# A change to a kernel

A Trainium2 kernel in raw Bass for eight cores. Each change is traced through the code before it is run; then its result is given, and at the end why.

## The inputs

From the reference program:

~~~python
kernel_name = 'mk_sandwich_d1_jaxref_2048_db4f90'
def setup_inputs(seed: int = 0):
    np.random.seed(seed)
    _w = jnp.asarray
    def _L0_attn_setup():
        import jax, jax.numpy as jnp
        import numpy as np
        N_HEADS = 32
        N_KV_HEADS = 8
        ROPE_THETA = 10000.0
        def _rope(x):
            B, S, H, D = x.shape
            inv_freq = 1.0 / ROPE_THETA ** (jnp.arange(0, D, 2, dtype=jnp.float32) / D)
            ang = jnp.arange(S, dtype=jnp.float32)[:, None] * inv_freq[None, :]
            cos = jnp.cos(ang)[None, :, None, :].astype(x.dtype)
            sin = jnp.sin(ang)[None, :, None, :].astype(x.dtype)
            x1 = x[..., 0::2]
            x2 = x[..., 1::2]
            r1 = x1 * cos - x2 * sin
            r2 = x1 * sin + x2 * cos
            return jnp.stack([r1, r2], axis=-1).reshape(B, S, H, D)
        key = jax.random.key(seed)
        ks = jax.random.split(key, 5)
        dim, kv_dim = (2048, 512)
        B, S = (2, 1024)
        s = 0.02
        return {'x': jax.random.normal(ks[0], (B, S, dim), dtype=jnp.float32), 'wq': jax.random.normal(ks[1], (dim, dim), dtype=jnp.float32) * s, 'wk': jax.random.normal(ks[2], (dim, kv_dim), dtype=jnp.float32) * s, 'wv': jax.random.normal(ks[3], (dim, kv_dim), dtype=jnp.float32) * s, 'wo': jax.random.normal(ks[4], (dim, dim), dtype=jnp.float32) * s}
    _L0_attn_in = _L0_attn_setup()
    def _L0_ffn_setup():
        import jax, jax.numpy as jnp
        import numpy as np
        @jax.custom_vjp
        def ste_sign(x):
            return jnp.sign(x)
        def _ste_fwd(x):
            return (jnp.sign(x), None)
        def _ste_bwd(_, g):
            return (g,)
        ste_sign.defvjp(_ste_fwd, _ste_bwd)
        D_MODEL = 2048
        D_HIDDEN = 8192
        key = jax.random.key(seed)
        k_x, k_up, k_dn = jax.random.split(key, 3)
        x = jax.random.normal(k_x, (2, 2048, D_MODEL), dtype=jnp.float32)
        up_weight = jax.random.normal(k_up, (D_HIDDEN, D_MODEL), dtype=jnp.float32) * 0.02
        down_weight = jax.random.normal(k_dn, (D_MODEL, D_HIDDEN), dtype=jnp.float32) * 0.02
        up_scale = jnp.ones((D_HIDDEN,), dtype=jnp.float32)
        down_scale = jnp.ones((D_MODEL,), dtype=jnp.float32)
        output_scale = jnp.ones((1,), dtype=jnp.float32)
        return {'x': x, 'up_weight': up_weight, 'down_weight': down_weight, 'up_scale': up_scale, 'down_scale': down_scale, 'output_scale': output_scale}
    _L0_ffn_in = _L0_ffn_setup()
    _d = {
        "L0_attn_x": _L0_attn_in["x"],
        "L0_attn_wq": _L0_attn_in["wq"],
        "L0_attn_wk": _L0_attn_in["wk"],
        "L0_attn_wv": _L0_attn_in["wv"],
        "L0_attn_wo": _L0_attn_in["wo"],
        "L0_ffn_up_weight": _L0_ffn_in["up_weight"],
        "L0_ffn_down_weight": _L0_ffn_in["down_weight"],
        "L0_ffn_up_scale": _L0_ffn_in["up_scale"],
        "L0_ffn_down_scale": _L0_ffn_in["down_scale"],
        "L0_ffn_output_scale": _L0_ffn_in["output_scale"],
    }
    _x0 = _d["L0_attn_x"]
    _d["L0_attn_x"] = jax.random.normal(jax.random.fold_in(jax.random.key(seed), 1), (2, 4096, 2048), dtype=_x0.dtype)
    del _x0
    return _d
~~~

## The kernel

This version passes the check below. Parts that the changes do not touch are left out, as marked.

~~~python
import numpy as np
from contextlib import ExitStack
import concourse.bass as bass
import concourse.mybir as mybir
from concourse.bass_utils import run_bass_kernel_spmd
F32 = mybir.dt.float32
BF16 = mybir.dt.bfloat16
AF = mybir.ActivationFunctionType
ALU = mybir.AluOpType
ENGINES = ("sync", "gpsimd", "tensor", "vector", "scalar")
KB = 1024
NT = 32
class Prog:
    def __init__(self, nc, block, stack):
        self.nc = nc
        self.block = block
        self.stack = stack
        self.buf = {e: [] for e in ENGINES}
        self.cnt = {}
        self.sems = {}
        self.seen = {e: {} for e in ENGINES}
    def sem(self, name):
        self.sems[name] = self.stack.enter_context(self.nc.semaphore(name))
        self.cnt[name] = 0
    def do(self, eng, fn, sig=None, inc=1):
        if sig is None:
            self.buf[eng].append(("op", fn, None, 0))
            return None
        self.cnt[sig] += inc
        self.buf[eng].append(("op", fn, sig, inc))
        return (sig, self.cnt[sig])
    def wait(self, eng, *toks):
        for tok in toks:
            if tok is None:
                continue
            sig, val = tok
            if val <= 0 or self.seen[eng].get(sig, 0) >= val:
                continue
            self.seen[eng][sig] = val
            self.buf[eng].append(("wait", sig, val))
    def now(self, sig):
        return (sig, self.cnt[sig])
    def v(self, fn):
        return self.do("vector", fn, "v")
    def s(self, fn):
        return self.do("scalar", fn, "s")
    def mm(self, out, lhsT, rhs, start, stop, sig=False):
        return self.do("tensor", lambda e: e.matmul(out, lhsT, rhs, start=start, stop=stop),
                       "t" if sig else None)
    def tr(self, out, in_, ident, sig=False):
        return self.do("tensor", lambda e: e.transpose(out, in_, ident), "t" if sig else None)
    def dma(self, eng, out, in_, sig):
        return self.do(eng, lambda e: e.dma_start(out=out, in_=in_), sig, 16)
    def flush(self):
# ... lines 55 to 70 left out
def build_nc():
    nc = bass.Bass("TRN2", target_bir_lowering=False)
    x = nc.dram_tensor("x", [4096, 2048], F32, kind="ExternalInput")
    wq = nc.dram_tensor("wq", [4 * 128, 8192], F32, kind="ExternalInput")
    wkv = nc.dram_tensor("wkv", [2 * 128, 8192], F32, kind="ExternalInput")
    wo = nc.dram_tensor("wo", [4 * 128, 8192], F32, kind="ExternalInput")
    upw = nc.dram_tensor("upw", [2048, 8192], F32, kind="ExternalInput")
    dnw = nc.dram_tensor("dnw", [2048, 8192], F32, kind="ExternalInput")
    ups = nc.dram_tensor("ups", [128, 64], F32, kind="ExternalInput")
    dns = nc.dram_tensor("dns", [1, 2048], F32, kind="ExternalInput")
    outsc = nc.dram_tensor("outsc", [1, 1], F32, kind="ExternalInput")
    csn = nc.dram_tensor("csn", [4096, 96], F32, kind="ExternalInput")
    ident = nc.dram_tensor("ident", [128, 128], F32, kind="ExternalInput")
    out = nc.dram_tensor("out", [1024, 2048], F32, kind="ExternalOutput")
    xr2sp = nc.dram_tensor("xr2sp", [1024, 2048], F32, kind="Internal")
    xsp = nc.dram_tensor("xsp", [24 * 128, 2048], BF16, kind="Internal")
    base = ((nc.sbuf_base + 63) // 64) * 64
    def at(name, kb, cols, dt, parts=128):
        return nc.alloc_sbuf_tensor_at(name, [parts, cols], dt, offset=base + int(kb * KB))
    stack = ExitStack()
    with stack, nc.Block() as block:
# ... lines 92 to 102 left out
        outs_sb = at("outs_sb", 0.625, 1, F32)
        bst = [at(f"bst{i}", 0.6875 + 0.125 * i, 24, F32) for i in range(2)]
        mv = [at(f"mv{i}", 0.9375 + 0.0625 * i, 8, F32) for i in range(2)]
        cs_own = at("cs_own", 1.0625, 8 * 96, F32)
        Z = 4.125
        KT = at("KT", Z, 4 * 4096, BF16)
        VT = at("VT", Z + 32, 4 * 32 * 192, BF16)
        xnT_own = at("xnT_own", Z + 80, 16 * 1024, BF16)
        aoT = [at(f"aoT{i}", Z + 128 + 16 * i, 16 * 512, BF16) for i in range(2)]
        QT = [[at(f"QT{h}{i}", Z + 160 + 8 * h + 4 * i, 4 * 512, BF16) for i in range(2)] for h in range(2)]
        wstg = [at(f"wstg{i}", Z + kb, 2048, F32) for i, kb in enumerate((184, 68, 160, 168))]
        wkv0 = at("wkv0", Z + 112, 16 * 512, BF16)
        wq0 = [at(f"wq0_{i}", Z + 128 + 16 * i, 16 * 512, BF16) for i in range(2)]
        xb = [at(f"xb{i}", Z + kb, 2048, F32) for i, kb in enumerate((16, 24, 184, 68))]
        xn = [at(f"xn{i}", Z + 176 + 4 * i, 2048, BF16) for i in range(2)]
        xnT_rg = [at(f"xnT_rg{i}", Z + 56 + 4 * i, 2048, BF16) for i in range(3)]
        rpS = [at(f"rpS{i}", Z + 192 + 2 * i, 512, F32) for i in range(2)]
        kS = [at(f"kS{i}", Z + 196 + 0.5 * i, 256, BF16) for i in range(2)]
        qS = [at(f"qS{i}", Z + 197 + i, 512, BF16) for i in range(2)]
        cs_rg = [at(f"cs_rg{i}", Z + 199 + 0.375 * i, 96, F32) for i in range(4)]
        wqA = at("wqA", Z + 112, 16 * 512, BF16)
        W2 = at("W2", Z + 176, 16 * 512, BF16)
        xnT_rl = [at(f"xnT_rl{i}", Z + 136 + 4 * i, 2048, BF16) for i in range(2)]
        rpF = [at(f"rpF{i}", Z + 152 + i, 256, F32) for i in range(2)]
        kvF = at("kvF", Z + 154, 512, F32)
        kqF = at("kqF", Z + 156, 1024, BF16)
        cs_f = [at(f"cs_f{i}", Z + 158 + 0.375 * i, 96, F32) for i in range(4)]
        NE = 4
        ex = [at(f"ex{i}", Z + 192 + 2 * i, 1024, BF16) for i in range(NE)]
        nsA = at("nsA", Z + 200, 512, F32)
        den = at("den", Z + 202, 256, F32)
        wo0 = at("wo0", Z + 80, 16 * 512, BF16)
        xn2T = [at("xn2Ta", Z + 96, 16 * 512, BF16), at("xn2Tb", Z + 32, 16 * 512, BF16)]
        yF = [at(f"yF{i}", Z + 112 + 8 * i, 2048, F32) for i in range(2)]
        xn2F = at("xn2F", Z + 160, 2048, BF16)
# ... lines 138 to 153 left out
        tpP = [ps0.enter_context(nc.psum_tensor(f"tpP{i}", [128, 1024], BF16)) for i in range(2)]
        kvP = [ps0.enter_context(nc.psum_tensor(f"kvP{i}", [128, 512], F32)) for i in range(2)]
        qP = [ps0.enter_context(nc.psum_tensor(f"qP{i}", [128, 512], F32)) for i in range(2)]
        ktP = ps0.enter_context(nc.psum_tensor("ktP", [128, 512], BF16))
        qtP = ps0.enter_context(nc.psum_tensor("qtP", [128, 512], BF16))
        t_eb = p.v(lambda e: e.memset(ebias[:], -20.0))
        t_eps = p.v(lambda e: e.memset(epsb[:], 1e-5))
        t_id = p.dma("gpsimd", id_bf[:], ident[:], "idl")
        t_ones = p.do("gpsimd", lambda e: e.memset(
            bass.AP(VT, 64, [[32 * 768, 128], [192, 64], [1, 64]]), 1.0), "g")
        t_x = [None] * NT
        xb_free = [None] * 4
        def load_x(t):
            if t >= NT:
                return
            p.wait("sync", xb_free[t % 4])
            t_x[t] = p.dma("sync", xb[t % 4][:], x[t * 128:(t + 1) * 128, :], "x%d" % (t % 4))
        def load_w(k):
            return p.dma("sync", wstg[k][:], wkv[0:128, k * 2048:(k + 1) * 2048], "sg%d" % k)
        def cast_w(k, t_l, eng):
            p.wait(eng, t_l)
# ... lines 175 to 186 left out
        t_xn = [None] * NT
# ... lines 188 to 205 left out
        def stats(t):
            if t >= NT:
                return
            b = t % 2
            p.wait("vector", t_x[t], bst_free[b])
            t_st = [p.v(lambda e, k=k: e.bn_stats(bst[b][:, k * 6:k * 6 + 6],
                                                  xb[t % 4][:, k * 512:(k + 1) * 512])) for k in range(4)]
            p.wait("vector", *t_st)
            t_ag[t] = p.v(lambda e: e.bn_aggr(mv[b][:, 0:2], bst[b][:]))
            p.wait("vector", t_ag[t])
            t_ng[t] = p.v(lambda e: e.tensor_scalar(mv[b][:, 5:6], mv[b][:, 0:1], -1.0, None, ALU.mult))
        def norm(t):
            if t >= NT:
                return
            b = t % 2
            ln_rstd(b, t_ag[t], t_ng[t])
            p.wait("scalar", t_x[t], xn_free[b])
            t_xn[t] = p.s(lambda e: e.activation(xn[b][:], xb[t % 4][:], AF.Identity,
                                                 bias=mv[b][:, 4:5], scale=mv[b][:, 3:4]))
            bst_free[b] = t_xn[t]
            xb_free[t % 4] = t_xn[t]
# ... lines 227 to 230 left out
        def turn(t):
            if t >= NT:
                return
            b = t % 2
            own = t < 8
            toks = []
            for h in range(2):
                p.wait("tensor", t_xn[t], tp_free[h], t_id)
                t_tp = None
                for j in range(8):
                    ic = h * 8 + j
                    t_tp = p.tr(tpP[h][:, j * 128:(j + 1) * 128], xn[b][:, ic * 128:(ic + 1) * 128],
                                id_bf[:], sig=(j == 7))
                xn_free[b] = t_tp
                if own:
                    dst = bass.AP(xnT_own, h * 8 * 1024 + t * 128, [[16 * 1024, 128], [1024, 8], [1, 128]])
                else:
                    dst = xnT_rg[t % 3][:, h * 1024:(h + 1) * 1024].rearrange("p (i c) -> p i c", c=128)
                p.wait("scalar", t_tp)
                if not own:
                    p.wait("scalar", rg_free[t % 3], t_xs[t - 3], *t_w0)
                tp_free[h] = p.s(lambda e, h=h, dst=dst: e.copy(
                    dst, tpP[h][:].rearrange("p (i c) -> p i c", c=128)))
                toks.append(tp_free[h])
            t_ev[t] = toks
        def spill(t):
            if 8 <= t < NT:
                p.wait("sync", *t_ev[t])
                t_xs[t] = p.dma("sync", xsp[(t - 8) * 128:(t - 7) * 128, :], xnT_rg[t % 3][:], "xs%d" % (t % 3))
        cs_free = [None] * 4
        rp_free = [None]
        def rope(src, n, cs, cso, dst, dst_free, rp, t_src, t_cs, at_=0):
            row = cs.shape[1]
            h = n // 64
            cosA = bass.AP(cs, cso, [[row, 128], [0, h], [1, 32], [0, 2]])
            sinA = bass.AP(cs, cso + 32, [[row, 128], [0, h], [2, 32], [1, 2]])
            col = src[1]
            swap = bass.AP(src[0], col + 1, [[512, 128], [64, h], [2, 32], [-1, 2]])
            p.wait("vector", t_src, t_cs, rp_free[0])
            p.v(lambda e: e.tensor_tensor(rp[0][:, 0:n].rearrange("p (h f q) -> p h f q", h=h, q=2),
                                          src[0][:, col:col + n].rearrange("p (h f q) -> p h f q", h=h, q=2),
                                          cosA, ALU.mult))
            t_b = p.v(lambda e: e.tensor_tensor(rp[1][:, 0:n].rearrange("p (h f q) -> p h f q", h=h, q=2),
                                                swap, sinA, ALU.mult))
            p.wait("vector", t_b, dst_free)
            rp_free[0] = p.v(lambda e: e.tensor_add(dst[:, at_:at_ + n], rp[0][:, 0:n], rp[1][:, 0:n]))
            return t_b, rp_free[0]
        def flip(src, n, dst, t_src, pool, pool_free):
            p.wait("tensor", t_src, pool_free)
            t_f = None
            for j in range(n // 128):
                t_f = p.tr(pool[:, j * 128:(j + 1) * 128], src[:, j * 128:(j + 1) * 128], id_bf[:],
                           sig=(j == n // 128 - 1))
            p.wait("vector", t_f)
            return t_f, p.v(lambda e: e.tensor_copy(dst, pool[:, 0:n].rearrange("p (j c) -> p j c", c=128)))
        def kt_dst(blk, t):
            return bass.AP(KT, blk * 8192 + t * 128, [[4 * 4096, 128], [4096, 2], [1, 128]])
        def vt_dst(blk, t):
            return bass.AP(VT, blk * 12288 + t * 192, [[32 * 768, 128], [6144, 2], [128, 2], [1, 64]])
        def qt_dst(b, t):
            return bass.AP(QT[t // 4][b % 2], (t % 4) * 128, [[4 * 512, 128], [512, 4], [1, 128]])
        t_kv = [None] * NT
        t_rk = [None] * NT
        kv_free = [[None, None], [None, None]]
        kS_free = [None, None]
# ... lines 296 to 299 left out
        def xnT_of(t, ic):
            if t < 8:
                return xnT_own[:, ic * 1024 + t * 128: ic * 1024 + t * 128 + 128]
            return xnT_rg[t % 3][:, ic * 128:(ic + 1) * 128]
        def kv_mm(t):
            b = t % 2
            p.wait("tensor", *kv_free[b])
            for ic in range(16):
                p.wait("tensor", t_ev[t][ic // 8], t_w0[ic // 4])
                t_kv[t] = p.mm(kvP[b][:], xnT_of(t, ic), wkv0[:, ic * 512:(ic + 1) * 512],
                               ic == 0, ic == 15, sig=(ic == 15))
            rg_free[t % 3] = t_kv[t]
        def kv_out(t):
            b = t % 2
            if t < 8:
                t_b, t_rk[t] = rope((kvP[b], 0), 256, cs_own, t * 96, kS[b], kS_free[b], rpS, t_kv[t], t_cso)
            else:
                t_b, t_rk[t] = rope((kvP[b], 0), 256, cs_rg[t % 4], 0, kS[b], kS_free[b], rpS, t_kv[t], t_csr[t])
                cs_free[t % 4] = t_b
            t_vt[0] = t_vt[1] = p.v(lambda e: e.tensor_copy(
                vt_dst(0, t), kvP[b][:, 256:512].rearrange("p (g a c) -> p g a c", g=2, a=2)))
            kv_free[b] = [t_b, t_vt[0]]
        def load_cs(t):
            if t < 8 or t >= NT:
                return
            p.wait("gpsimd", cs_free[t % 4])
            t_csr[t] = p.dma("gpsimd", cs_rg[t % 4][:], csn[t * 128:(t + 1) * 128, :], "cs%d" % (t % 4))
        def k_flip(t):
            kS_free[t % 2], kt_free[0] = flip(kS[t % 2], 256, kt_dst(0, t), t_rk[t], ktP, kt_free[0])
            t_kt[0] = t_kt[1] = kt_free[0]
        t_q0 = [None] * 16
        t_rq0 = [None] * 16
        q_free = [None, None]
        qS_free = [None, None]
        qt_free = [None]
        t_qt = {}
        def q0_mm(i):
            b, t = i // 8, i % 8
            p.wait("tensor", t_wq0[b], q_free[i % 2])
            for ic in range(16):
                t_q0[i] = p.mm(qP[i % 2][:], xnT_own[:, ic * 1024 + t * 128: ic * 1024 + t * 128 + 128],
                               wq0[b][:, ic * 512:(ic + 1) * 512], ic == 0, ic == 15, sig=(ic == 15))
        def q0_rope(i):
            q_free[i % 2], t_rq0[i] = rope((qP[i % 2], 0), 512, cs_own, (i % 8) * 96, qS[i % 2], qS_free[i % 2],
                                           rpS, t_q0[i], t_cso)
        def q0_flip(i):
            qS_free[i % 2], qt_free[0] = flip(qS[i % 2], 512, qt_dst(i // 8, i % 8), t_rq0[i], qtP, qt_free[0])
            t_qt[i // 8, i % 8] = qt_free[0]
        t_wq0 = [None, None]
        def load_wq0(b, after):
            p.wait("gpsimd", after)
            for k in range(4):
                t_wq0[b] = p.dma("gpsimd", wq0[b][:, k * 2048:(k + 1) * 2048],
                                 wq[b * 128:(b + 1) * 128, k * 2048:(k + 1) * 2048], "wql")
        t_w0 = [None] * 4
        stats(0)
        norm(0)
        turn(0)
        t_w0[0] = xb_free[2] = cast_w(0, l_w[0], "vector")
        load_x(2)
# ... lines 360 to 371 left out
        stats(3)
        qi = q_flipped = 0
        for t in range(NT):
            kv_mm(t)
            norm(t + 3)
            load_x(t + 7)
            turn(t + 2)
            spill(t + 2)
            if t == 1:
                load_wq0(0, t_xn[3])
                for c in range(8, 12):
                    load_cs(c)
            if t >= 1:
                k_flip(t - 1)
            if qi > q_flipped:
                q0_flip(qi - 1)
                q_flipped = qi
            kv_out(t)
            stats(t + 4)
            load_cs(t + 4 if t >= 8 else 0)
            if t == 8:
                load_wq0(1, t_kv[8])
            if t >= 8 and qi < 16 and t % 3 != 2:
                q0_mm(qi)
                q0_rope(qi)
                qi += 1
        k_flip(NT - 1)
        if qi == 16 and (1, 7) not in t_qt:
            q0_flip(15)
        p.wait("gpsimd", p.now("s"), p.now("t"), p.now("xs0"), p.now("xs1"), p.now("xs2"))
        t_ones2 = p.do("gpsimd", lambda e: e.memset(
            bass.AP(VT, 64 * 192 + 64, [[32 * 768, 128], [192, 64], [1, 64]]), 1.0), "g")
        stage1 = (p.now("v"), p.now("s"), p.now("t"))
        p.wait("tensor", *stage1)
        ps0.close()
        ps2 = stack.enter_context(ExitStack())
        sc = [ps2.enter_context(nc.psum_tensor(f"sc{i}", [128, 1024], F32)) for i in range(3)]
        pv = ps2.enter_context(nc.psum_tensor("pv", [128, 512], F32))
        fP = ps2.enter_context(nc.psum_tensor("fP", [128, 512], F32))
# ... lines 411 to 413 left out
        NS = len(steps)
        t_s = [None] * NS
        t_e = [None] * NS
        t_pv = [None] * NS
        pv_free = [None]
        qt_used = {}
        now = [0]
        vec = [0.0]
        def s_mm(s):
            if s >= NS:
                return
            hf, pi, qs, k2 = steps[s]
            pp, j = pi // 4, pi % 4
            if k2 == 0 and qs == 0 and j == 0:
                for t in range(4 * hf, 4 * hf + 4):
                    p.wait("tensor", t_qt[pp, t])
            if s >= 3:
                p.wait("tensor", t_e[s - 3])
                p.wait("tensor", t_kt[pp], t_vt[pp])
            q_ = QT[hf][pp % 2]
            for c in range(2):
                for r in range(2):
                    k0 = pp * 4096 + (2 * k2 + c) * 128
                    t_s[s] = p.mm(sc[s % 3][:, r * 512 + c * 256:r * 512 + c * 256 + 256],
                                  KT[64 * r:64 * r + 64, k0:k0 + 128],
                                  q_[64 * r:64 * r + 64, j * 512 + qs * 256:j * 512 + qs * 256 + 256],
                                  True, True, sig=(c == 1 and r == 1))
            qt_used[hf, pp] = t_s[s]
        def s_exp(s):
            if s >= NS:
                return
            p.wait("scalar", t_s[s], t_eb, t_pv[s - NE] if s >= NE else None)
            t_e[s] = p.s(lambda e: e.activation(ex[s % NE][:], sc[s % 3][:], AF.Exp,
                                                bias=ebias[:], scale=0.125))
        def s_pv(g):
            for s in (g, g + 1):
                hf, pi, qs, k2 = steps[s]
                pp = pi // 4
                p.wait("tensor", t_e[s], t_ones, t_ones2)
                if k2 == 0:
                    p.wait("tensor", pv_free[0])
                for c in range(2):
                    for r in range(2):
                        o = pp * 6144 + (2 * k2 + c) * 192 + 128 * r
                        p.do("tensor", lambda e, s=s, o=o, r=r, c=c, k2=k2: e.matmul(
                            pv[64 * r:64 * r + 64, 0:256], VT[:, o:o + 64],
                            ex[s % NE][:, r * 512 + c * 256:r * 512 + c * 256 + 256],
                            start=k2 == 0 and c == 0, stop=k2 == 15 and c == 1, skip_group_check=True))
            for s in (g, g + 1):
                k2 = steps[s][3]
                for r in range(2):
                    for c in range(2):
                        k = 2 * r + c
                        t_pv[s] = p.do("tensor", lambda e, s=s, r=r, c=c, k=k, k2=k2: e.matmul(
                            pv[32 * k:32 * k + 32, 256:512], VT[:, 64:96],
                            ex[s % NE][:, r * 512 + c * 256:r * 512 + c * 256 + 256],
                            start=False, stop=k2 == 15, skip_group_check=True), "t" if k == 3 else None)
        ns_free = [None]
        t_ao = {}
        def s_norm(s):
            hf, pi, qs, k2 = steps[s]
            p.wait("vector", t_pv[s], ns_free[0])
            t_a = p.v(lambda e: e.tensor_copy(nsA[:], pv[:]))
            pv_free[0] = t_a
            vec_busy(0.8)
            behind.append(s_divide(t_a, hf, pi, qs))
        def s_divide(t_a, hf, pi, qs):
            yield
            p.wait("vector", t_a)
            for k in range(4):
                p.v(lambda e, k=k: e.tensor_copy(den[32 * k:32 * k + 32, :], nsA[32 * (k ^ 1):32 * (k ^ 1) + 32, 256:512]))
            p.wait("vector", p.now("v"))
            t_d = p.v(lambda e: e.tensor_add(den[:], den[:], nsA[:, 256:512]))
            vec_busy(1.8)
# ... lines 488 to 501 left out
        def vec_busy(us):
            vec[0] = max(vec[0], now[0] + 0.3) + us
            return vec[0]
        def until(at_):
            while now[0] < at_ + 0.2:
                yield
        f_free = [None]
        t_wl = {}
        def load_blk(buf, dst, src, row, waits):
            t_wl[buf] = []
            for k in range(4):
                p.wait("gpsimd", *(waits[k] if waits else ()))
                t_wl[buf].append(p.dma("gpsimd", dst[:, k * 2048:(k + 1) * 2048],
                                       src[row * 128:(row + 1) * 128, k * 2048:(k + 1) * 2048],
                                       "%s%d" % (buf, k)))
        kqF_free = [None]
        kvF_free = [None]
        rl_used = [None]
        def out_of_psum(tk):
            p.wait("vector", tk, kvF_free[0])
            f_free[0] = p.v(lambda e: e.tensor_copy(kvF[:], fP[:]))
        def flip8(dst, t_src):
            p.wait("tensor", t_src, f_free[0])
            t_f = None
            for j in range(8):
                t_f = p.tr(fT[:, j * 128:(j + 1) * 128], kqF[:, j * 128:(j + 1) * 128], id_bf[:], sig=(j == 7))
                if j % 4 == 3:
                    yield 1
            kqF_free[0] = t_f
            p.wait("vector", t_f)
            f_free[0] = p.v(lambda e: e.tensor_copy(dst, fT[:, 0:1024].rearrange("p (a j c) -> p a j c", j=4, c=128)))
            yield from until(vec_busy(1.2))
        def q_pair(b, t0, buf, w_sb):
            tk = None
            for i in range(2):
                t = t0 + i
                p.wait("tensor", f_free[0])
                for ic in range(16):
                    p.wait("tensor", t_wl[buf][ic // 4])
                    tk = p.mm(fP[:], xnT_own[:, ic * 1024 + t * 128: ic * 1024 + t * 128 + 128],
                              w_sb[:, ic * 512:(ic + 1) * 512], ic == 0, ic == 15, sig=(ic == 15))
                    yield 1
                out_of_psum(tk)
                at_ = vec_busy(0.8)
                for h in range(2):
                    t_b, t_r = rope((kvF, h * 256), 256, cs_own, t * 96, kqF, kqF_free[0], rpF, f_free[0], t_cso,
                                    i * 512 + h * 256)
                kvF_free[0] = t_b
                vec_busy(2.6)
                yield from until(at_ if i == 0 else vec[0])
            yield from until(256 * (t0 // 4) + 128 * (b - 1))
            p.wait("vector", qt_used[t0 // 4, b - 2])
            yield from flip8(bass.AP(QT[t0 // 4][b % 2], (t0 % 4) * 128, [[4 * 512, 128], [128, 2], [512, 4], [1, 128]]),
                             t_r)
            t_qt[b, t0] = t_qt[b, t0 + 1] = f_free[0]
            q_last[0] = tk
        q_last = [None]
        t_rl = {}
        t_cf = {}
        rl_free = [None, None]
        cf_free = [None] * 4
        def reload(r):
            if r >= 48:
                return
            t = 8 + r % 24
            p.wait("sync", rl_free[r % 2], t_xs[t])
            t_rl[r] = p.dma("sync", xnT_rl[r % 2][:], xsp[(t - 8) * 128:(t - 7) * 128, :], "rl%d" % (r % 2))
            p.wait("sync", cf_free[r % 4])
            t_cf[r] = p.dma("sync", cs_f[r % 4][:], csn[t * 128:(t + 1) * 128, :], "cf%d" % (r % 4))
        def kv_fill(g, order, n_rl):
            pp = 2 + g
            todo = None
            tk = None
            for t0 in order:
                p.wait("tensor", f_free[0])
                for i in range(2):
                    t = t0 + i
                    r = n_rl + i
                    if t >= 8:
                        p.wait("tensor", t_rl[r])
                    for ic in range(16):
                        p.wait("tensor", t_wl["wb"][2 * g + ic // 8])
                        lhs = (xnT_own[:, ic * 1024 + t * 128: ic * 1024 + t * 128 + 128] if t < 8
                               else xnT_rl[r % 2][:, ic * 128:(ic + 1) * 128])
                        w0 = g * 4096 + ic * 256
                        tk = p.do("tensor", lambda e, lhs=lhs, i=i, ic=ic, w0=w0: e.matmul(
                            fP[:, i * 256:(i + 1) * 256], lhs, W2[:, w0:w0 + 256],
                            start=ic == 0 and i == 0, stop=ic == 15, skip_group_check=True),
                            "t" if ic == 15 else None)
                        yield 0.5
                    if t >= 8:
                        rl_free[r % 2] = rl_used[0] = tk
                        if i == 0:
                            reload(r + 2)
                out_of_psum(tk)
                yield from until(vec_busy(0.8))
                if todo is not None:
                    yield from todo()
                    todo = None
                src = bass.AP(kvF, 128, [[512, 128], [256, 2], [64, 2], [1, 64]])
                dst = bass.AP(VT, pp * 6144 + t0 * 192, [[32 * 768, 128], [192, 2], [128, 2], [1, 64]])
                p.wait("vector", p.now("v"))
                t_vt[pp] = p.v(lambda e, src=src, dst=dst: e.tensor_copy(dst, src))
                for i in range(2):
                    t, r = t0 + i, n_rl + i
                    if t < 8:
                        t_b, t_r = rope((kvF, i * 256), 128, cs_own, t * 96, kqF, kqF_free[0], rpF, t_vt[pp], t_cso,
                                        (t % 8) * 128)
                    else:
                        t_b, t_r = rope((kvF, i * 256), 128, cs_f[r % 4], 0, kqF, kqF_free[0], rpF, t_vt[pp], t_cf[r],
                                        (t % 8) * 128)
                        cf_free[r % 4] = t_b
                kvF_free[0] = t_b
                vec_busy(2.4)
                if t0 >= 8:
                    reload(n_rl + 3)
                    n_rl += 2
                if t0 % 8 == 6:
                    def todo(t0=t0, t_r=t_r):
                        yield from flip8(bass.AP(KT, pp * 4096 + (t0 - 6) * 128,
                                                 [[4 * 4096, 128], [512, 2], [128, 4], [1, 128]]), t_r)
                        t_kt[pp] = f_free[0]
            yield from until(vec[0])
            yield from todo()
            kv_last[g] = tk
            kv_done[g] = True
        kv_last = [None, None]
        kv_done = [False, False]
        def q_fill():
            s1 = (p.now("t"), p.now("v"), p.now("s"))
            p.wait("vector", *[p.now("xs%d" % k) for k in range(3)])
            load_blk("wb", W2, wkv, 1, [s1] * 4)
            load_blk("wa", wqA, wq, 2, [s1] * 4)
            p.wait("sync", *s1)
            for r in range(2):
                reload(r)
            yield from until(10)
            yield from kv_fill(0, range(0, 32, 2), 0)
            for t in (0, 2):
                yield from q_pair(2, t, "wa", wqA)
            yield from kv_fill(1, [*range(8, 32, 2), *range(0, 8, 2)], 24)
            load_blk("wb", W2, wq, 3, [(kv_last[0],)] * 2 + [(kv_last[1],)] * 2)
            for t in (0, 2):
                yield from q_pair(3, t, "wb", W2)
            for t in (4, 6):
                yield from q_pair(2, t, "wa", wqA)
            for t in (4, 6):
                yield from q_pair(3, t, "wb", W2)
            wo_free[0] = [(q_last[0],)] * 4
            load_blk("wf", wo0, wo, 0, wo_free[0])
            load_panels(3, "wp3", [q_last[0]])
            t_qdone[0] = p.now("v")
# ... lines 654 to 661 left out
        t_x2T = [None] * 8
        t_n = [None] * 4
        def o_acc(t, q, grab):
            b = t % 2
            for t_ in range(t):
                yield from o_turn(t_)
            p.wait("tensor", f_free[0])
            tk = None
            for ic in range(16):
                while (0, ic) not in t_ao:
                    yield
                p.wait("tensor", t_wl["wf"][ic // 4], t_ao[0, ic])
                tk = p.mm(fP[:], aoT[0][:, ic * 512 + t * 128: ic * 512 + t * 128 + 128],
                          wo0[:, ic * 512:(ic + 1) * 512], ic == 0, ic == 15, sig=(ic == 15 or (grab and ic % 4 == 3)))
# ... lines 676 to 678 left out
            while t >= 2 and t_n[t - 2] is None:
                yield
            p.wait("vector", tk, yF_free[b], bF_free[b], t_sp[t - 2] if t >= 2 else None)
            f_free[0] = p.v(lambda e: e.tensor_copy(yF[b][:, q * 512:(q + 1) * 512], fP[:]))
            at_ = vec_busy(0.8)
            p.wait("vector", f_free[0])
            p.v(lambda e: e.bn_stats(bst[b][:, q * 6:q * 6 + 6], yF[b][:, q * 512:(q + 1) * 512]))
            vec_busy(0.75)
            yield from until(at_)
        def o_scalars(b):
            p.wait("vector", p.now("v"))
            t_ag = p.v(lambda e: e.bn_aggr(mv[b][:, 0:2], bst[b][:]))
            p.wait("vector", t_ag)
# ... lines 692 to 697 left out
        def o_norm(t):
            b = t % 2
            y = yF[b]
            def load_xh(c):
                p.wait("sync", xF_free[0], t_xn[NT - 1], qt_used[0, 3])
                return p.dma("sync", xresF[:], x[t * 128:(t + 1) * 128, c * 1024:(c + 1) * 1024], "x0")
            while t >= 1 and t_n[t - 1] is None:
# ... lines 705 to 727 left out
            while t >= 1 and t_x2T[t - 1] is None:
                yield
            p.wait("vector", xn2F_free[0], qt_used[0, 2])
            t_ = p.v(lambda e: e.tensor_scalar(xn2F[:], y[:], mv[b][:, 3:4], mv[b][:, 4:5], ALU.mult, ALU.add))
            bF_free[b] = t_
# ... lines 733 to 735 left out
        def o_turn(t):
            if t_n[t] is None or t_x2T[t] is not None:
                return
            for h in range(2):
                p.wait("tensor", t_n[t], f_free[0])
                t_tp = None
                for j in range(8):
                    t_tp = p.tr(fT[:, j * 128:(j + 1) * 128], xn2F[:, (h * 8 + j) * 128:(h * 8 + j + 1) * 128],
                                id_bf[:], sig=(j == 7))
                    if j % 4 == 3:
                        yield 1
                xn2F_free[0] = t_tp
                p.wait("vector", t_tp)
                f_free[0] = p.v(lambda e, h=h: e.tensor_copy(
                    bass.AP(xn2T[0], h * 8 * 512 + t * 128, [[16 * 512, 128], [512, 8], [1, 128]]),
                    fT[:, 0:1024].rearrange("p (i c) -> p i c", c=128)))
                yield from until(vec_busy(1.0))
            t_x2T[t] = f_free[0]
        def o_fill():
            for a in (0, 2):
                for q in range(4):
                    if a or q:
                        load_blk("wf", wo0, wo, q, wo_free[0])
                    wo_free[0] = [None] * 4
                    for t in (a, a + 1):
                        yield from o_acc(t, q, t == a + 1)
                        if q == 3:
                            behind.append(o_norm(t))
            load_blk("wf", wo0, wo, 0, wo_free[0])
            load_panels(2, "wp2", [wo_free[0][3][0]])
            for t in (2, 3):
                while t_x2T[t] is None:
                    yield
                    yield from o_turn(t)
            load_panels(1, "wp1", [t_n[2], t_n[3], t_sp[2], t_sp[3]])
        credit = [0.0]
        def step():
            credit[0] = min(credit[0] + (1.13 if now[0] < 3 * NS // 4 else 1.25), 4.0)
            while credit[0] > 0:
                c = next(fill, None)
                if c is None:
                    break
                credit[0] -= c
            for g in list(behind):
                if next(g, 1) == 1:
                    behind.remove(g)
        t_wp = [None] * 4
        def load_panels(q, sig, waits):
            p.wait("gpsimd", *waits)
            for k in range(4):
                t_wp[q] = p.dma("gpsimd", wo_q[q][:, k * 2048:(k + 1) * 2048],
                                wo[q * 128:(q + 1) * 128, k * 2048:(k + 1) * 2048], sig)
        def fills():
            yield from q_fill()
            yield from o_fill()
        def ready(s):
            if s >= NS:
                return True
            hf, pi, qs, k2 = steps[s]
            pp = pi // 4
            return pp < 2 or kv_done[pp - 2] and all((pp, t) in t_qt for t in range(4 * hf, 4 * hf + 4))
        fill = fills()
        for s in range(3):
            s_mm(s)
        s_exp(0)
        s_exp(1)
        for g in range(0, NS, 2):
            now[0] = g
            while not ready(g + 4):
                now[0] += 1
                step()
            s_mm(g + 3)
            s_mm(g + 4)
            s_exp(g + 2)
            s_exp(g + 3)
            s_pv(g)
            if g % 16 == 14:
                s_norm(g + 1)
            step()
            now[0] = g + 1
            step()
        while t_x2T[3] is None or behind:
            now[0] += 1
            step()
        ps2.close()
        ps3 = stack.enter_context(ExitStack())
        woP = [ps3.enter_context(nc.psum_tensor(f"woP{i}", [128, 2048], F32)) for i in range(2)]
        wo_free2 = [t_e[NS - 1], p.now("v")]
        xres_free = [None, None]
        t_xn2 = [None] * 8
# ... lines 826 to 834 left out
        def stage_w(n, k, sl, eng="sync"):
            src, row = (upw, (n // 8) * 4 + n % 8) if n % 8 < 4 else (dnw, (n // 8) * 4 + n % 8 - 4)
            p.wait(eng, stg_free[sl])
            t_ld[n, k] = p.dma(eng, stg[sl][:], src[row * 128:(row + 1) * 128, k * 2048:(k + 1) * 2048],
                               "sg%d" % sl)
        def sign_w(n, k, sl):
            p.wait("scalar", t_ld[n, k], pan_free[n % 2])
            t_sign[n, k] = p.s(lambda e: e.activation(
                pan[n % 2][:, k * 2048:(k + 1) * 2048], stg[sl][:], AF.Sign))
            stg_free[sl] = t_sign[n, k]
        def load_panel(n):
            for k in range(4):
                stage_w(n, k, k)
                sign_w(n, k, k)
        def load_res(t):
            if t >= 8:
                return
            p.wait("sync", xres_free[t % 2])
            t_xr[t] = p.dma("sync", xres[t % 2][:], x[t * 128:(t + 1) * 128, :], "x%d" % (t % 2))
        def wo_mm(t):
# ... lines 855 to 858 left out
            def one(q, ic):
                p.wait("tensor", *(t_wl["wf"] if q == 0 else [t_wp[q]]))
                p.wait("tensor", t_ao[1, ic])
                toks[q] = p.mm(woP[b][:, q * 512:(q + 1) * 512],
# ... lines 863 to 905 left out
        def run(g):
            for _ in g:
                pass
# ... lines 909 to 929 left out
        stage_w(0, 1, 1)
        p.wait("sync", t_x2T[3], xF_free[0])
        load_res(4)
        p.wait("sync", t_ao[1, 15])
# ... lines 934 to 963 left out
        def up(n, hcl, s_):
            U = (n // 8) % 2
# ... lines 966 to 975 left out
            hq = (n // 8) * 16 + hc
            p.wait("vector", tk, t_ups, hid_free[s_])
            t_hid[hc, s_] = p.v(lambda e: e.tensor_scalar(
                hid[s_][:, hc * 512:(hc + 1) * 512], half[U][:, a * 1024 + s_ * 512:a * 1024 + (s_ + 1) * 512],
# ... lines 980 to 1041 left out
        rest = []
        p.wait("tensor", *t_x2T[0:4])
        for hcl in range(4):
            up(0, hcl, 0)
# ... lines 1046 to 1050 left out
        t_outs = p.dma("sync", outs_sb[:], bass.AP(outsc, 0, [[0, 128], [1, 1]]), "c1")
        p.wait("sync", t_x2T[7])
        t_dns = p.dma("sync", sf_sb[:], bass.AP(dns, 0, [[0, 128], [1, 2048]]), "cso")
        for i in range(4):
            acc_free[1, i] = wo_free2[1]
        p.wait("tensor", *t_x2T[4:8])
        for hcl in range(4):
            t_um = up(0, hcl, 1)
        pan_free[0] = t_um
        load_panel(2)
        for qt in range(4):
            U = qt % 2
# ... lines 1063 to 1115 left out
        while rest:
            add_out(*rest.pop(0))
        p.wait("sync", p.now("so"))
        p.flush()
    return nc
def _heads():
    order = []
    for pp in range(4):
        for j in range(4):
            order += [8 * pp + j, 8 * pp + 4 + j]
    return order
# ... lines 1127 to 1139 left out
    def rows(w):
        return np.ascontiguousarray(np.asarray(w).reshape(16, 128, 512).transpose(1, 0, 2)).reshape(128, 8192)
# ... lines 1142 to 1178 left out
~~~

## The check

Each version is built for the chip and then run in the instruction-level simulator with its race detector on. The run must end, and the outputs must be finite and agree with the reference within bounds. A version can fail by a data race, a semaphore race, a deadlock, NaN or inf, wrong values, a read of memory that it has not written, or a refusal by the build. The simulator fills memory that was never written with NaN and refuses most reads of bytes that still belong to an earlier tile.

## Change 1, to the kernel above

~~~diff
--- before.py
+++ after.py
@@ -106,13 +106,14 @@
         cs_own = at("cs_own", 1.0625, 8 * 96, F32)
         Z = 4.125
         KT = at("KT", Z, 4 * 4096, BF16)
-        VT = at("VT", Z + 32, 4 * 32 * 192, BF16)
+        VT = at("VT", Z + 32, 4 * 32 * 128, BF16)
+        ones = at("ones", 4.0625, 32, BF16)
         xnT_own = at("xnT_own", Z + 80, 16 * 1024, BF16)
         aoT = [at(f"aoT{i}", Z + 128 + 16 * i, 16 * 512, BF16) for i in range(2)]
         QT = [[at(f"QT{h}{i}", Z + 160 + 8 * h + 4 * i, 4 * 512, BF16) for i in range(2)] for h in range(2)]
         wstg = [at(f"wstg{i}", Z + kb, 2048, F32) for i, kb in enumerate((184, 68, 160, 168))]
-        wkv0 = at("wkv0", Z + 112, 16 * 512, BF16)
-        wq0 = [at(f"wq0_{i}", Z + 128 + 16 * i, 16 * 512, BF16) for i in range(2)]
+        wkv0 = at("wkv0", Z + 144, 16 * 512, BF16)
+        wq0 = at("wq0", Z + 128, 16 * 512, BF16)
         xb = [at(f"xb{i}", Z + kb, 2048, F32) for i, kb in enumerate((16, 24, 184, 68))]
         xn = [at(f"xn{i}", Z + 176 + 4 * i, 2048, BF16) for i in range(2)]
         xnT_rg = [at(f"xnT_rg{i}", Z + 56 + 4 * i, 2048, BF16) for i in range(3)]
@@ -127,8 +128,8 @@
         kvF = at("kvF", Z + 154, 512, F32)
         kqF = at("kqF", Z + 156, 1024, BF16)
         cs_f = [at(f"cs_f{i}", Z + 158 + 0.375 * i, 96, F32) for i in range(4)]
-        NE = 4
-        ex = [at(f"ex{i}", Z + 192 + 2 * i, 1024, BF16) for i in range(NE)]
+        NE = 8
+        ex = [at(f"ex{i}", Z + (192 if i < 4 else 56) + 2 * i, 1024, BF16) for i in range(NE)]
         nsA = at("nsA", Z + 200, 512, F32)
         den = at("den", Z + 202, 256, F32)
         wo0 = at("wo0", Z + 80, 16 * 512, BF16)
@@ -159,8 +160,7 @@
         t_eb = p.v(lambda e: e.memset(ebias[:], -20.0))
         t_eps = p.v(lambda e: e.memset(epsb[:], 1e-5))
         t_id = p.dma("gpsimd", id_bf[:], ident[:], "idl")
-        t_ones = p.do("gpsimd", lambda e: e.memset(
-            bass.AP(VT, 64, [[32 * 768, 128], [192, 64], [1, 64]]), 1.0), "g")
+        t_ones = p.do("gpsimd", lambda e: e.memset(ones[:], 1.0), "g")
         t_x = [None] * NT
         xb_free = [None] * 4
         def load_x(t):
@@ -286,7 +286,7 @@
         def kt_dst(blk, t):
             return bass.AP(KT, blk * 8192 + t * 128, [[4 * 4096, 128], [4096, 2], [1, 128]])
         def vt_dst(blk, t):
-            return bass.AP(VT, blk * 12288 + t * 192, [[32 * 768, 128], [6144, 2], [128, 2], [1, 64]])
+            return bass.AP(VT, blk * 8192 + t * 128, [[4 * 4096, 128], [4096, 2], [1, 128]])
         def qt_dst(b, t):
             return bass.AP(QT[t // 4][b % 2], (t % 4) * 128, [[4 * 512, 128], [512, 4], [1, 128]])
         t_kv = [None] * NT
@@ -317,7 +317,7 @@
                 t_b, t_rk[t] = rope((kvP[b], 0), 256, cs_rg[t % 4], 0, kS[b], kS_free[b], rpS, t_kv[t], t_csr[t])
                 cs_free[t % 4] = t_b
             t_vt[0] = t_vt[1] = p.v(lambda e: e.tensor_copy(
-                vt_dst(0, t), kvP[b][:, 256:512].rearrange("p (g a c) -> p g a c", g=2, a=2)))
+                vt_dst(0, t), kvP[b][:, 256:512].rearrange("p (g c) -> p g c", g=2)))
             kv_free[b] = [t_b, t_vt[0]]
         def load_cs(t):
             if t < 8 or t >= NT:
@@ -335,22 +335,18 @@
         t_qt = {}
         def q0_mm(i):
             b, t = i // 8, i % 8
-            p.wait("tensor", t_wq0[b], q_free[i % 2])
+            p.wait("tensor", t_wq0[0], q_free[i % 2])
             for ic in range(16):
                 t_q0[i] = p.mm(qP[i % 2][:], xnT_own[:, ic * 1024 + t * 128: ic * 1024 + t * 128 + 128],
-                               wq0[b][:, ic * 512:(ic + 1) * 512], ic == 0, ic == 15, sig=(ic == 15))
+                               wq0[:, ic * 512:(ic + 1) * 512], ic == 0, ic == 15, sig=(ic == 15))
         def q0_rope(i):
             q_free[i % 2], t_rq0[i] = rope((qP[i % 2], 0), 512, cs_own, (i % 8) * 96, qS[i % 2], qS_free[i % 2],
                                            rpS, t_q0[i], t_cso)
         def q0_flip(i):
             qS_free[i % 2], qt_free[0] = flip(qS[i % 2], 512, qt_dst(i // 8, i % 8), t_rq0[i], qtP, qt_free[0])
             t_qt[i // 8, i % 8] = qt_free[0]
-        t_wq0 = [None, None]
-        def load_wq0(b, after):
-            p.wait("gpsimd", after)
-            for k in range(4):
-                t_wq0[b] = p.dma("gpsimd", wq0[b][:, k * 2048:(k + 1) * 2048],
-                                 wq[b * 128:(b + 1) * 128, k * 2048:(k + 1) * 2048], "wql")
+        t_wq0 = [None]
+        t_wl = {"wa": []}
         t_w0 = [None] * 4
         stats(0)
         norm(0)
@@ -378,7 +374,10 @@
             turn(t + 2)
             spill(t + 2)
             if t == 1:
-                load_wq0(0, t_xn[3])
+                p.wait("gpsimd", t_xn[3])
+                for k in range(4):
+                    t_wq0[0] = p.dma("gpsimd", wq0[:, k * 2048:(k + 1) * 2048],
+                                     wq[0:128, k * 2048:(k + 1) * 2048], "wql")
                 for c in range(8, 12):
                     load_cs(c)
             if t >= 1:
@@ -389,18 +388,18 @@
             kv_out(t)
             stats(t + 4)
             load_cs(t + 4 if t >= 8 else 0)
-            if t == 8:
-                load_wq0(1, t_kv[8])
-            if t >= 8 and qi < 16 and t % 3 != 2:
+            if t == 24:
+                p.wait("gpsimd", t_kv[t])
+                for k in range(4):
+                    t_wl["wa"].append(p.dma("gpsimd", wqA[:, k * 2048:(k + 1) * 2048],
+                                            wq[128:256, k * 2048:(k + 1) * 2048], "wa%d" % k))
+            if t >= 8 and t % 3 == 1:
                 q0_mm(qi)
                 q0_rope(qi)
                 qi += 1
         k_flip(NT - 1)
-        if qi == 16 and (1, 7) not in t_qt:
-            q0_flip(15)
-        p.wait("gpsimd", p.now("s"), p.now("t"), p.now("xs0"), p.now("xs1"), p.now("xs2"))
-        t_ones2 = p.do("gpsimd", lambda e: e.memset(
-            bass.AP(VT, 64 * 192 + 64, [[32 * 768, 128], [192, 64], [1, 64]]), 1.0), "g")
+        if q_flipped < 8:
+            q0_flip(7)
         stage1 = (p.now("v"), p.now("s"), p.now("t"))
         p.wait("tensor", *stage1)
         ps0.close()
@@ -449,23 +448,24 @@
             for s in (g, g + 1):
                 hf, pi, qs, k2 = steps[s]
                 pp = pi // 4
-                p.wait("tensor", t_e[s], t_ones, t_ones2)
+                p.wait("tensor", t_e[s], t_ones)
                 if k2 == 0:
                     p.wait("tensor", pv_free[0])
                 for c in range(2):
                     for r in range(2):
-                        o = pp * 6144 + (2 * k2 + c) * 192 + 128 * r
+                        o = pp * 4096 + (2 * k2 + c) * 128 + 64 * r
                         p.do("tensor", lambda e, s=s, o=o, r=r, c=c, k2=k2: e.matmul(
                             pv[64 * r:64 * r + 64, 0:256], VT[:, o:o + 64],
                             ex[s % NE][:, r * 512 + c * 256:r * 512 + c * 256 + 256],
                             start=k2 == 0 and c == 0, stop=k2 == 15 and c == 1, skip_group_check=True))
-            for s in (g, g + 1):
+        def s_sum(g):
+            for s in range(g, g + 4):
                 k2 = steps[s][3]
                 for r in range(2):
                     for c in range(2):
                         k = 2 * r + c
                         t_pv[s] = p.do("tensor", lambda e, s=s, r=r, c=c, k=k, k2=k2: e.matmul(
-                            pv[32 * k:32 * k + 32, 256:512], VT[:, 64:96],
+                            pv[32 * k:32 * k + 32, 256:512], ones[:],
                             ex[s % NE][:, r * 512 + c * 256:r * 512 + c * 256 + 256],
                             start=False, stop=k2 == 15, skip_group_check=True), "t" if k == 3 else None)
         ns_free = [None]
@@ -506,7 +506,6 @@
             while now[0] < at_ + 0.2:
                 yield
         f_free = [None]
-        t_wl = {}
         def load_blk(buf, dst, src, row, waits):
             t_wl[buf] = []
             for k in range(4):
@@ -549,12 +548,13 @@
                 kvF_free[0] = t_b
                 vec_busy(2.6)
                 yield from until(at_ if i == 0 else vec[0])
-            yield from until(256 * (t0 // 4) + 128 * (b - 1))
-            p.wait("vector", qt_used[t0 // 4, b - 2])
+            if b >= 2:
+                yield from until(256 * (t0 // 4) + 128 * (b - 1))
+                p.wait("vector", qt_used[t0 // 4, b - 2])
             yield from flip8(bass.AP(QT[t0 // 4][b % 2], (t0 % 4) * 128, [[4 * 512, 128], [128, 2], [512, 4], [1, 128]]),
                              t_r)
             t_qt[b, t0] = t_qt[b, t0 + 1] = f_free[0]
-            q_last[0] = tk
+            q_last[0] = tk; print("q", b, t0, now[0])
         q_last = [None]
         t_rl = {}
         t_cf = {}
@@ -598,8 +598,8 @@
                 if todo is not None:
                     yield from todo()
                     todo = None
-                src = bass.AP(kvF, 128, [[512, 128], [256, 2], [64, 2], [1, 64]])
-                dst = bass.AP(VT, pp * 6144 + t0 * 192, [[32 * 768, 128], [192, 2], [128, 2], [1, 64]])
+                src = bass.AP(kvF, 128, [[512, 128], [256, 2], [1, 128]])
+                dst = bass.AP(VT, pp * 4096 + t0 * 128, [[4 * 4096, 128], [128, 2], [1, 128]])
                 p.wait("vector", p.now("v"))
                 t_vt[pp] = p.v(lambda e, src=src, dst=dst: e.tensor_copy(dst, src))
                 for i in range(2):
@@ -623,20 +623,24 @@
                         t_kt[pp] = f_free[0]
             yield from until(vec[0])
             yield from todo()
-            kv_last[g] = tk
-            kv_done[g] = True
+            kv_last[g] = tk; print("kv", g, now[0])
+            kv_done[g] = 30 in order or g == 1
         kv_last = [None, None]
         kv_done = [False, False]
         def q_fill():
             s1 = (p.now("t"), p.now("v"), p.now("s"))
             p.wait("vector", *[p.now("xs%d" % k) for k in range(3)])
             load_blk("wb", W2, wkv, 1, [s1] * 4)
-            load_blk("wa", wqA, wq, 2, [s1] * 4)
             p.wait("sync", *s1)
             for r in range(2):
                 reload(r)
-            yield from until(10)
-            yield from kv_fill(0, range(0, 32, 2), 0)
+            for t in (0, 2):
+                yield from q_pair(1, t, "wa", wqA)
+            yield from kv_fill(0, range(0, 16, 2), 0)
+            for t in (4, 6):
+                yield from q_pair(1, t, "wa", wqA)
+            load_blk("wa", wqA, wq, 2, [(q_last[0],)] * 4)
+            yield from kv_fill(0, range(16, 32, 2), 8)
             for t in (0, 2):
                 yield from q_pair(2, t, "wa", wqA)
             yield from kv_fill(1, [*range(8, 32, 2), *range(0, 8, 2)], 24)
@@ -750,7 +754,7 @@
                     bass.AP(xn2T[0], h * 8 * 512 + t * 128, [[16 * 512, 128], [512, 8], [1, 128]]),
                     fT[:, 0:1024].rearrange("p (i c) -> p i c", c=128)))
                 yield from until(vec_busy(1.0))
-            t_x2T[t] = f_free[0]
+            t_x2T[t] = f_free[0]; print("x2T", t, now[0])
         def o_fill():
             for a in (0, 2):
                 for q in range(4):
@@ -769,13 +773,17 @@
                     yield from o_turn(t)
             load_panels(1, "wp1", [t_n[2], t_n[3], t_sp[2], t_sp[3]])
         credit = [0.0]
-        def step():
-            credit[0] = min(credit[0] + (1.13 if now[0] < 3 * NS // 4 else 1.25), 4.0)
+        def filling(least):
+            if credit[0] < least:
+                return
             while credit[0] > 0:
                 c = next(fill, None)
                 if c is None:
                     break
                 credit[0] -= c
+        def step(s, rate):
+            now[0] = s
+            credit[0] = min(credit[0] + rate, 8.0)
             for g in list(behind):
                 if next(g, 1) == 1:
                     behind.remove(g)
@@ -793,30 +801,33 @@
                 return True
             hf, pi, qs, k2 = steps[s]
             pp = pi // 4
-            return pp < 2 or kv_done[pp - 2] and all((pp, t) in t_qt for t in range(4 * hf, 4 * hf + 4))
+            return pp == 0 or (pp < 2 or kv_done[pp - 2]) and all((pp, t) in t_qt for t in range(4 * hf, 4 * hf + 4))
         fill = fills()
         for s in range(3):
             s_mm(s)
         s_exp(0)
         s_exp(1)
         for g in range(0, NS, 2):
-            now[0] = g
+            now[0] = max(now[0], g)
             while not ready(g + 4):
-                now[0] += 1
-                step()
+                step(now[0] + 1, 2.0)
+                filling(0)
             s_mm(g + 3)
             s_mm(g + 4)
             s_exp(g + 2)
             s_exp(g + 3)
             s_pv(g)
+            if g % 4 == 2:
+                s_sum(g - 2)
             if g % 16 == 14:
                 s_norm(g + 1)
-            step()
-            now[0] = g + 1
-            step()
+            rate = 1.33 if g < 5 * NS // 8 else 1.25
+            step(g, rate)
+            step(g + 1, rate)
+            filling(1 if g % 4 == 2 else 5.5)
         while t_x2T[3] is None or behind:
-            now[0] += 1
-            step()
+            step(now[0] + 1, 2.0)
+            filling(0)
         ps2.close()
         ps3 = stack.enter_context(ExitStack())
         woP = [ps3.enter_context(nc.psum_tensor(f"woP{i}", [128, 2048], F32)) for i in range(2)]
~~~

### Trace

1. The diff, in order (KiB from Z):
 - `VT` shrinks to 32 KiB, 32..64. `ones` is 64 B at base+4.0625.
 - `wkv0` moves to 144..160. `wq0` is one buffer, 128..144.
 - `NE = 8`: `ex0..3` stay at 192..200, `ex4..7` at 64..72.
 - The gpsimd ones memset targets `ones`. `vt_dst` and the V copy use stride 128.
 - `q0_mm` covers only block 0. `t_wl` is created early. At t == 24 `wqA` is loaded, semaphores `wa0..3`.
 - q0 runs at t % 3 == 1. `t_ones2`, with its gpsimd waits on s, t and xs0..2, is removed.
 - `s_pv` is split: row sums move to `s_sum`, four steps at a time.
 - `q_pair` accepts b = 1. `kv_fill(0)` runs in two parts, with debugging prints.
 - `ready`, `step`, `filling` and the main loop change the credit schedule.

2. `ones`: `cs_own` is 768 fp32 = 3072 B from 1.0625, ending at 4.0625. `ones` is 32 bf16 = 64 B, ending at 4.125 = Z. It fits exactly. Its writer is the gpsimd memset, and `s_pv` waits on `t_ones` before any `s_sum`. As stationary operand [128, 32] it gives 32 output partitions, matching `pv[32 * k:32 * k + 32, ...]`.

3. V layout. Stage 1 writes blocks 0 and 1: `blk * 8192 + t * 128`, counts 2, 128, with step 4096. The last element is 4096+31*128+127 = 8191, so 32..48. The reader uses `pp * 4096 + (2 * k2 + c) * 128 + 64 * r`, at most 16383+1 with its 64 columns. `kv_fill` writes `pp * 4096 + t0 * 128` with two rows of 128. These agree. Block 3 occupies 56..64, over `xnT_rg[0..1]`; the vector engine's `p.wait("vector", *[p.now("xs%d" % k) ...])` orders that against the spills.

4. Stage 1 weights. `wkv0` 144..160, `wq0` 128..144, `wqA` 112..128 and `xnT_own` 80..112 are disjoint. In stage 2, `kvF`, `rpF` and `kqF` lie inside old `wkv0`. `out_of_psum` waits on a tensor token later than every stage 1 matmul, and `reload` waits on `s1` before touching 136..144. No conflict there.

5. q0 count: t = 10, 13, 16, 19, 22, 25, 28, 31 gives eight. Each flip comes one trip later, and the last is caught by `if q_flipped < 8: q0_flip(7)`. All `t_qt[0, t]` exist.

6. Block 1 queries. `t_wl["wa"]` has four tokens, each `wa_k` at 16. `q_pair(1, t)` reads them, then `load_blk("wa", wqA, wq, 2, [(q_last[0],)] * 4)` waits for the last reading matmul and takes them to 32. Could a wait for 16 meet the wrong increment? No, the second increment follows the first's consumer. `QT[h][1]` has no earlier block user, and its `wstg` bytes were consumed before the tensor's `stage1` wait.

7. `kv_fill(0)` in parts: the first covers t0 = 0..14, reloads r = 0..7. The second starts at r = 8, t = 8 + 8 = 16, matching `range(16, 32, 2)`. `kv_done[0]` is set only after the second, since 30 is in its order. The fill before step 128 costs about 68 for block 1, t0 = 0 and 2, against about 170 credit. `ready` holds pp 1 until all four `t_qt` exist. No dependency cycle appears.

8. `s_sum`: at g = 2 it covers steps 0..3, at g = 14 steps 12..15, before `s_norm(15)`. `s_exp(g + 2)` needs `t_pv[g - 6]`. For g = 8 that is step 2, summed at g = 2; for g = 10 it is step 4, summed at g = 6. The tokens exist. The value matmul with `start` clears the bank's bits in its two quadrants at k2 == 0, c == 0; the later sums into 256:512 find bits clear and overwrite, then accumulate. The r = 0 and r = 1 starts are in different quadrants, which the Trainium skill (PSUM) treats as independent.

9. The new `ex` buffers. `ex4` begins at 56 + 8 = 64, `ex5` at 66, `ex6` at 68, `ex7` at 70. Earlier tenants are `xnT_rg[2]` at 64..68, and `xb[3]` and `wstg[1]` at 68..76. The latter two have engine readers: `stats`, `norm`, the casts. Scalar's first `ex6` write waits on `t_s[6]`, from a tensor that waited for `stage1` (v, s, t). Closed for 68..72.

10. Question: who still reads 64..68 when `ex4` is first written? Readers of `xnT_rg[2]` are matmuls and spill DMAs. t = 29 is the last with t % 3 == 2; `spill(29)` issues on sync during loop trip 27, signalling `xs2`. Its token `t_xs[29]` would be awaited by scalar in `turn(32)`, which returns at once since NT = 32. `turn(31)` waits only on `t_xs[28]`, and `turn(29)` on `t_xs[26]`.

11. Does another path carry `xs2` to scalar? `stage1` holds only v, s and t. The gpsimd wait on `p.now("xs2")`, which reached the tensor through `t_ones2`, is removed. The vector wait on xs sits in `q_fill`, which starts at the first `next(fill)`. After g = 0 credit is 2.66 against `filling(5.5)`, so nothing runs. At g = 2 `s_exp(4)` is emitted before `filling(1)`: it waits on `t_s[4]` and `t_eb`; `s >= NE` is false. `t_s[4]` depends on `t_e[1]` and stage 1. `ex5`, also in `xnT_rg[2]`, is written in the same trip.

12. Could sync order imply it? The last `load_x` is issued at t = 24, before `spill(29)`, and spills 30 and 31 are not awaited by scalar either. The Trainium skill (DMA: Bandwidth & Descriptors) makes the full completion count the ordering available, and issue order is not completion. The DMA's read of `xnT_rg[2]` and scalar's write of `ex4` and `ex5` are therefore unordered. On a usual schedule the spill, issued several trips earlier, has long finished, so values would probably be right; the missing edge remains.

13. Remaining places. Lines 411 to 413, part of `s_divide` and the `wo_q` addresses are left out, so reuse of 64..72 after attention cannot be settled. The prints run at build time and are harmless.

14. Weighing: layout, counts, query tokens and sums close. The one open access is the `Exp` write at step 4 over bytes the t = 29 spill still owns, with no wait on `xs2` in any printed chain to scalar. It is missing on every schedule, so the race detector is expected to report it first.

Verdict before the run: it fails with a data race (chance of passing: 14 in 100).

### Result

The version failed with a data race.

~~~text
RaceCondition: Single-core race (core 0)
WRITE(ex4_105) without proper synchronization with prior op READ(xnT_rg2_78) that updates xs2 to 128, but this WRITE only waited on xs2 >= 112. The prior op is SDMA packets on HWDGE queue of SP (qSPDynamicHW) engines 0,1,2,3,4,5,6,7,8,9,10,11,12,13,14,15 (#57 on engine 0).
Prior Instruction I-275 :  SP DMACopy out=[dt.bfloat16@xsp_set+5505024:[[2048, 128], [1, 2048]]] in=[dt.bfloat16@xnT_rg2_78_set:[[2048, 128], [1, 2048]]] queue=qSPDynamicHW mode=Copy oob_is_err=True cce_op=AluOpType.bypass single_packet=False ant_dge_precooked=True  update:S[xs2]+=16
Current Instruction I-26560 : ACT Activation out=[dt.bfloat16@ex4_105_set:[[1024, 128], [1, 1024]]] in=[dt.float32@sc1_set:[[1024, 128], [1, 1024]], dt.float32@ebias_47_set:[[1, 128], [1, 1]], 0.125, 0] func=ActivationFunctionType.Exp  update:S[s]++1
~~~

## Trying a fix

Steps 10 and 11 found this fault: the prior READ of `xnT_rg2` is `spill(29)`, raising `xs2` to 128; the ACT write is `s_exp(4)` into `ex4`; the 112 is `t_xs[26]`, awaited in `turn(29)`. The tensor's wait before attention must restore the removed edge.

~~~diff
--- before.py
+++ after.py
@@ -402,5 +402,5 @@
             q0_flip(7)
         stage1 = (p.now("v"), p.now("s"), p.now("t"))
-        p.wait("tensor", *stage1)
+        p.wait("tensor", *stage1, *[p.now("xs%d" % k) for k in range(3)])
         ps0.close()
         ps2 = stack.enter_context(ExitStack())
~~~

Every `s_exp` waits on a `t_s` token that follows this tensor wait, so `ex4` and `ex5` come after all spills. Each `xs` semaphore has eight spills and ends at 128, all issued earlier on sync without needing attention, so no cycle forms and no space is added. The remaining risk is a hidden fault in the reordered fill: `xnT_rl` against `aoT[0]`, or reuse of 64..72 in lines left out. Chance of passing: 77 in 100.

The patched version failed with a data race.

~~~text
RaceCondition: Single-core race (core 0)
WRITE(aoT0_58) without proper synchronization with prior op WRITE(xnT_rl0_91) that updates rl0 to 368, but this WRITE only waited on rl0 >= 352. The prior op is SDMA packets on HWDGE queue of SP (qSPDynamicHW) engines 0,1,2,3,4,5,6,7,8,9,10,11,12,13,14,15 (#148 on engine 0).
Prior Instruction I-480 :  SP DMACopy out=[dt.bfloat16@xnT_rl0_91_set:[[2048, 128], [1, 2048]]] in=[dt.bfloat16@xsp_set+5242880:[[2048, 128], [1, 2048]]] queue=qSPDynamicHW mode=Copy oob_is_err=True cce_op=AluOpType.bypass single_packet=False ant_dge_precooked=True  update:S[rl0]+=16
Current Instruction I-24375 : DVE TensorTensor out=[dt.bfloat16@aoT0_58_set+4096:[[8192, 128], [1, 256]]] in=[dt.float32@nsA_109_set:[[512, 128], [1, 256]], dt.float32@den_110_set:[[256, 128], [1, 256]]] op=AluOpType.mult  update:S[v]++1
~~~

### A second try, on top of the first

The first fault is gone; another that it hid now shows. `xsp` offset 5242880 is t = 28, hence r = 44 in `kv_fill(1)`, and 23 loads raise `rl0` to 368. The DVE write at `aoT0` + 4096 is block 2's first, at 136 KiB, `xnT_rl[0]`'s bytes. Change 1 put 128 units of block 1 queries before that fill, while `ready` asks only for `kv_done[0]` and queries, so block 2's write is emitted with only r = 42 (352) awaited. The repair tried here finishes every reload's use first. Gating `ready` on the `out_of_psum` after the last reloads gives vector that order; a wait in `s_divide` could not name unissued loads. The same slip threatens `aoT[1]` from 152 against `rpF`, `kvF`, `kqF` while block 3 queries run, so half 1 waits for `(3, 7)`.

~~~diff
--- before.py
+++ after.py
@@ -595,4 +595,6 @@
                             reload(r + 2)
                 out_of_psum(tk)
+                if g == 1 and t0 == 30:
+                    rl_done[0] = True
                 yield from until(vec_busy(0.8))
                 if todo is not None:
@@ -628,4 +630,5 @@
         kv_last = [None, None]
         kv_done = [False, False]
+        rl_done = [False]
         def q_fill():
             s1 = (p.now("t"), p.now("v"), p.now("s"))
@@ -802,4 +805,6 @@
             hf, pi, qs, k2 = steps[s]
             pp = pi // 4
+            if pp >= 2 and not (rl_done[0] if hf == 0 else (3, 7) in t_qt):
+                return False
             return pp == 0 or (pp < 2 or kv_done[pp - 2]) and all((pp, t) in t_qt for t in range(4 * hf, 4 * hf + 4))
         fill = fills()
~~~

At `t0 == 30` vector has waited for r = 46 and 47, so all reloads precede block 2's output writes in its stream. The half 1 gate likewise ends the query scratch first. Neither gate needs a later attention step, provided the left-out step order runs blocks 0 and 1 of both halves first, as the `until` limits suggest; then no endless build loop arises. A further fault in left-out reuse of 64..72 could remain. Chance of passing: 70 in 100.

The patched version passed the check.

The pass confirms that both races are gone; the version was not run on a chip. The first try's "must restore" is too strong: a scalar wait on `xs2` before `s_exp(4)` would do. Nor would the removed edge have covered `ex4`: the tensor met `t_ones2` in `s_pv(0)`, and `t_s[4]` is emitted before that. The second try's 128 units count only the matmuls of the block 1 queries; the transposes of the four `flip8` calls add 8, which makes 136. No run tested the half 1 gate alone; its need, like the step order, rests on left-out lines.

## Why change 1 failed

For the first race, the rule comes from the message and the Trainium skill (DMA: Bandwidth & Descriptors): only the full completion count shows that a DMA is done. Before the change `ex` lay wholly at Z+192..200. `t_ones2` also carried gpsimd's xs waits to the tensor in `s_pv(0)`, ahead of the `t_pv[0]` that `s_exp(4)` waited for with four buffers. With eight buffers `s_exp(4)` waits for no `t_pv`, so the new place of `ex4` and `NE = 8` make this race even if `t_ones2` stays. A chip lacks the order too, and a late spill would store wrong bytes in `xsp`. By timing it has likely finished; not run.

For the second, a wait can name only tokens that exist when it is emitted. Reloads and block 2's output share bytes, so the emission order of fill and attention decides correctness. Before the change only the pace kept them apart: with the transposes counted, 264 + 68 + 196 = 528 units up to the last reload's use, against 512 × 1.13, about 578, of credit by step 512, where block 2 likely begins. Afterwards it is 664 against 512 × 1.33, about 681, before what the cap on credit discards at `until` yields. That margin is smaller, and `ready` did not guard it.

The trace in hindsight. The forecast was right. Steps 10 and 11 decided it: they name the t = 29 spill, scalar's last wait on `xs2` at `t_xs[26]`, and `s_exp(4)` emitted ahead of the vector's xs wait.

Step 14's "The one open access" does not hold, since a second race lay behind the first. Step 4 took `xnT_rl` against stage 1 only, and step 7 weighed the credit before step 128 but not block 2's output in `aoT[0]` against the reloads still to come.

The simulator pass supports the closings on the V layout, `ones`, block 1 queries, `kv_fill` parts and `s_sum`, since the patched version keeps them. Step 13 left open the later reuse of 64..72; the patched version keeps `ex4..7` there, and the simulator reported nothing on those bytes.

To carry over. When a change moves a buffer onto bytes that a DMA last read, or drops or bypasses a wait that ordered such a reuse, compare the semaphore's final count with the highest value the new writer's chain has waited for. When it adds work to a paced fill whose buffers share bytes with the main loop's outputs, check that an explicit gate or a fixed emission order, and not the pace, puts the fill's last use first.
